# A change to a kernel

A Trainium2 kernel in Tile for eight cores. Each change is traced through the code before it is run; then its result is given, and at the end why.

## The inputs

From the reference program:

~~~python
kernel_name = 'mk_seq_postln_d1_jaxref_r4_92fd38'
_drawn_inputs = setup_float32
def setup_float32(seed: int=0):
    np.random.seed(seed)
    _w = jnp.asarray
    def _L0_attn_setup():
        import jax, jax.numpy as jnp
        import numpy as np
        EMBED_DIM = 256
        PROJ_DIM = 64
        key = jax.random.key(0)
        kx, kq, kk = jax.random.split(key, 3)
        x = jax.random.normal(kx, (8, 1024, EMBED_DIM), dtype=jnp.float32)
        scale = 1.0 / PROJ_DIM ** 0.5
        q_proj = jax.random.normal(kq, (EMBED_DIM, PROJ_DIM), dtype=jnp.float32) * scale
        k_proj = jax.random.normal(kk, (EMBED_DIM, PROJ_DIM), dtype=jnp.float32) * scale
        return {'x': x, 'q_proj': q_proj, 'k_proj': k_proj}
    _L0_attn_in = _L0_attn_setup()
    def _L0_ffn_setup():
        import jax, jax.numpy as jnp
        import numpy as np
        B, S, D, H, E, F, K = (2, 256, 256, 16, 8, 1024, 2)
        EPS = 1e-05
        def _layernorm(x, g, b):
            mu = jnp.mean(x, axis=-1, keepdims=True)
            var = jnp.mean(jnp.square(x - mu), axis=-1, keepdims=True)
            return (x - mu) * jax.lax.rsqrt(var + EPS) * g + b
        key = jax.random.key(0)
        ks = jax.random.split(key, 12)
        w = lambda k, shape: jax.random.normal(k, shape, dtype=jnp.float32) * 0.02
        return {'x': jax.random.normal(ks[0], (B, S, D), dtype=jnp.float32), 'ln1_g': jnp.ones((D,), jnp.float32), 'ln1_b': jnp.zeros((D,), jnp.float32), 'ln2_g': jnp.ones((D,), jnp.float32), 'ln2_b': jnp.zeros((D,), jnp.float32), 'Wq': w(ks[1], (D, D)), 'Wk': w(ks[2], (D, D)), 'Wv': w(ks[3], (D, D)), 'Wo': w(ks[4], (D, D)), 'Wg': w(ks[5], (D, E)), 'W1': w(ks[6], (E, D, F)), 'b1': jnp.zeros((E, F), jnp.float32), 'W2': w(ks[7], (E, F, D)), 'b2': jnp.zeros((E, D), jnp.float32)}
    _L0_ffn_in = _L0_ffn_setup()
    _d = {'L0_attn_x': _L0_attn_in['x'], 'L0_attn_q_proj': _L0_attn_in['q_proj'], 'L0_attn_k_proj': _L0_attn_in['k_proj'], 'L0_ffn_ln1_g': _L0_ffn_in['ln1_g'], 'L0_ffn_ln1_b': _L0_ffn_in['ln1_b'], 'L0_ffn_ln2_g': _L0_ffn_in['ln2_g'], 'L0_ffn_ln2_b': _L0_ffn_in['ln2_b'], 'L0_ffn_Wq': _L0_ffn_in['Wq'], 'L0_ffn_Wk': _L0_ffn_in['Wk'], 'L0_ffn_Wv': _L0_ffn_in['Wv'], 'L0_ffn_Wo': _L0_ffn_in['Wo'], 'L0_ffn_Wg': _L0_ffn_in['Wg'], 'L0_ffn_W1': _L0_ffn_in['W1'], 'L0_ffn_b1': _L0_ffn_in['b1'], 'L0_ffn_W2': _L0_ffn_in['W2'], 'L0_ffn_b2': _L0_ffn_in['b2']}
    _x0 = _d['L0_attn_x']
    _d['L0_attn_x'] = jax.random.normal(jax.random.fold_in(jax.random.key(0), 1), (1, 4096, 256), dtype=_x0.dtype)
    del _x0
    return _d
def setup_float32(seed=0):
    import zlib
    import numpy as np
    out = dict(_drawn_inputs(seed))
    spreads = {'L0_ffn_ln1_g': (1.0, 0.6),
     'L0_ffn_ln1_b': (0.0, 0.8),
     'L0_ffn_ln2_g': (1.0, 0.6),
     'L0_ffn_ln2_b': (0.0, 0.409),
     'L0_ffn_b1': (0.0, 0.618),
     'L0_ffn_b2': (0.0, 0.1)}
    factors = {'L0_ffn_Wq': 8.0, 'L0_ffn_Wk': 8.0}
    for name, (base, spread) in spreads.items():
        noise = np.random.default_rng([zlib.crc32(name.encode()), seed]).standard_normal(out[name].shape)
        drawn = base * np.exp(spread * noise) if base else spread * noise
        out[name] = jnp.asarray(drawn.astype(out[name].dtype))
    for name, factor in factors.items():
        out[name] = (out[name] * factor).astype(out[name].dtype)
    return out
def setup_inputs():
    return {k: jnp.asarray(v).astype(jnp.bfloat16) for k, v in setup_float32(0).items()}
~~~

## The kernel

This version passes the check below.

~~~python
import concourse.bass as bass
import concourse.tile as tile
from concourse import mybir
from concourse.masks import make_identity
BF = mybir.dt.bfloat16
F32 = mybir.dt.float32
U32 = mybir.dt.uint32
ACT = mybir.ActivationFunctionType
ALU = mybir.AluOpType
AX = mybir.AxisListType
GROUPS = [list(range(8))]
EPS = 1e-5
NB = 4
NE = 8
def input_shard_spec():
    return {"L0_attn_x": (None, ("core_a", "core_b", "hbm"), None)}
def kernel(tc, ins, outs):
    nc = tc.nc
    out = outs[0]
    x = ins["L0_attn_x"]
    from contextlib import ExitStack
    with ExitStack() as es:
        const = es.enter_context(tc.sbuf_pool(name="const", bufs=1))
        work = es.enter_context(tc.sbuf_pool(name="work", bufs=2))
        one = es.enter_context(tc.sbuf_pool(name="one", bufs=1))
        pro_cm = tc.sbuf_pool(name="pro", bufs=1)
        pro = pro_cm.__enter__()
        pacc = es.enter_context(tc.psum_pool(name="pacc", bufs=1))
        pms = es.enter_context(tc.psum_pool(name="pms", bufs=1))
        psc_cm = tc.psum_pool(name="psc", bufs=2)
        psc = psc_cm.__enter__()
        nc.scalar.preload_act_table_set("natural_log_exp_and_others")
        def score_tile(shape, dt=F32):
            return psc.tile(shape, dt, name="score", tag="score", padded_shape=None) if False else psc.tile(shape, dt, name="score", tag="score")
        def misc_tile(shape, dt=F32):
            return pms.tile(shape, dt, name="misc", tag="misc")
        ident = const.tile([128, 128], BF, name="ident")
        make_identity(nc, ident[:])
        xs = pro.tile([128, 4, 256], BF, name="xs")
        nc.sync.dma_start(out=xs[:], in_=x[0, :, :].rearrange("(p t) d -> p t d", t=4))
        wqk = pro.tile([128, 2, 2, 64], BF, name="wqk")
        nc.sync.dma_start(out=wqk[:, 0], in_=ins["L0_attn_k_proj"][:, :].rearrange("(c p) e -> p c e", p=128))
        nc.sync.dma_start(out=wqk[:, 1], in_=ins["L0_attn_q_proj"][:, :].rearrange("(c p) e -> p c e", p=128))
        wraw = pro.tile([128, 2, 2, 256], BF, name="wraw")
        nc.scalar.dma_start(out=wraw[:, 0], in_=ins["L0_ffn_Wq"][:, :].rearrange("(c p) e -> p c e", p=128))
        nc.scalar.dma_start(out=wraw[:, 1], in_=ins["L0_ffn_Wk"][:, :].rearrange("(c p) e -> p c e", p=128))
        rows = const.tile([72, 128], BF, name="rows")
        nc.sync.dma_start(out=rows[0:64, :], in_=ins["L0_ffn_b1"][:, :].rearrange("e (c p) -> (e c) p", p=128))
        for n, nm in enumerate(["ln1_g", "ln1_b", "ln2_g", "ln2_b"]):
            nc.sync.dma_start(out=rows[64 + 2 * n : 66 + 2 * n, :], in_=ins["L0_ffn_" + nm][:].rearrange("(c p) -> c p", p=128))
        wv = const.tile([128, 2, 256], BF, name="wv")
        nc.sync.dma_start(out=wv[:], in_=ins["L0_ffn_Wv"][:, :].rearrange("(c p) e -> p c e", p=128))
        wo = const.tile([128, 4, 256], BF, name="wo")
        nc.gpsimd.memset(wo[:], 0.0)
        for j in range(4):
            nc.sync.dma_start(
                out=wo[32 * j : 32 * j + 16, :, :], in_=ins["L0_ffn_Wo"][:, :].rearrange("(g j e) d -> j e g d", g=4, j=4)[j]
            )
        wg = const.tile([128, 2, 8], BF, name="wg")
        nc.sync.dma_start(out=wg[:], in_=ins["L0_ffn_Wg"][:, :].rearrange("(c p) e -> p c e", p=128))
        b2 = const.tile([8, 256], BF, name="b2")
        nc.sync.dma_start(out=b2[:], in_=ins["L0_ffn_b2"][:, :])
        w1 = const.tile([128, 8, 2, 1024], BF, name="w1")
        w2 = const.tile([128, 8, 8, 256], BF, name="w2")
        bones = const.tile([128, 4, 32], BF, name="bones")
        nc.vector.memset(bones[:], 0.0)
        for j in range(4):
            nc.vector.memset(bones[32 * j : 32 * j + 32, j, 16:17], 1.0)
        selc = const.tile([128, 4], BF, name="selc")
        for j in range(4):
            nc.vector.tensor_copy(selc[:, j : j + 1], ident[:, 32 * j + 16 : 32 * j + 17])
        onesc = const.tile([128, 1], BF, name="onesc")
        nc.vector.memset(onesc[:], 1.0)
        eps2 = const.tile([128, 1], F32, name="eps2")
        nc.vector.memset(eps2[:], EPS * EPS)
        epsb = const.tile([128, 1], F32, name="epsb")
        nc.vector.memset(epsb[:], EPS)
        kpad = const.tile([128, 2, 2, 4, 4, 32], BF, name="kpad")
        nc.vector.memset(kpad[:], 0.0)
        iota8 = const.tile([128, 8], F32, name="iota8")
        for e in range(NE):
            nc.vector.memset(iota8[:, e : e + 1], float(e))
        order = tc.manual_schedule(engines={mybir.EngineType.PE, mybir.EngineType.Activation})
        order.__enter__()
        def warm(n):
            p = misc_tile([128, 512])
            for _ in range(n):
                nc.tensor.matmul(p[:], lhsT=ident[:], rhs=kpad[:, 0, 0].rearrange("p g j e -> p (g j e)"), start=True, stop=True)
        xT = pro.tile([128, 2, 4, 128], BF, name="xT", tag="xT")
        for c in range(2):
            pt = score_tile([128, 4, 128], BF)
            for t in range(4):
                nc.tensor.transpose(pt[:, t, :], xs[:, t, c * 128 : c * 128 + 128], ident[:])
            if c == 0:
                nc.vector.tensor_copy(xT[:, 0], pt[:])
            else:
                nc.scalar.copy(xT[:, 1], pt[:])
        pk = misc_tile([128, 4, 64])
        for t in range(4):
            for c in range(2):
                nc.tensor.matmul(pk[:, t, :], lhsT=xT[:, c, t, :], rhs=wqk[:, 0, c, :], start=c == 0, stop=c == 1)
        kp = pro.tile([128, 4, 64], BF, name="kp", tag="kp")
        nc.scalar.activation(kp[:], pk[:], ACT.Exp)
        pq = score_tile([64, 512])
        for c in range(2):
            nc.tensor.matmul(pq[:], lhsT=wqk[:, 1, c, :], rhs=xT[:, c].rearrange("p t k -> p (t k)"), start=c == 0, stop=c == 1)
        pkv = score_tile([64, 256])
        for t in range(4):
            nc.tensor.matmul(pkv[:], lhsT=kp[:, t, :], rhs=xs[:, t, :], start=t == 0, stop=t == 3)
        kvp = pro.tile([64, 256], BF, name="kvp")
        nc.vector.tensor_copy(kvp[:], pkv[:])
        kva = pro.tile([64, 8, 256], BF, name="kva")
        with tc.collective(replica_groups=GROUPS, shared_outs=[kva[:]], sems=1) as cc:
            cc.remote_dma_broadcast_einops(kva[:], kvp[:], remote_sem=cc.sems[0], repeat="R p f -> S p R f")
            cc.wait_inc(cc.sems[0], 16, acquire=[kva[:]])
        qp = pro.tile([64, 512], BF, name="qp")
        nc.scalar.activation(qp[:], pq[:], ACT.Exp)
        for n in range(2):
            nc.vector.tensor_copy(
                kpad[:, n, :, :, :, 0:16], wraw[:, n].rearrange("p c (g j e) -> p c g j e", g=4, j=4)
            )
        vecs = const.tile([128, 72], F32, name="vecs")
        pv = misc_tile([128, 72], BF)
        nc.tensor.transpose(pv[:], rows[:], ident[0:72, 0:72])
        nc.vector.tensor_copy(vecs[:], pv[:])
        b1v = vecs[:, 0:64]
        pcm = misc_tile([128, 4])
        nc.tensor.matmul(pcm[:, 0:1], lhsT=bones[:].rearrange("p a b -> p (a b)"), rhs=onesc[:], start=True, stop=True)
        cm = const.tile([128, 1], F32, name="cm")
        nc.vector.tensor_scalar(cm[:], pcm[:, 0:1], 1.0 / 32, None, op0=ALU.mult)
        ncm = const.tile([128, 1], F32, name="ncm")
        nc.vector.tensor_scalar(ncm[:], pcm[:, 0:1], -1.0 / 32, None, op0=ALU.mult)
        pz = misc_tile([128, 4])
        for t in range(4):
            nc.tensor.matmul(pz[:, t : t + 1], lhsT=qp[:, t * 128 : t * 128 + 128], rhs=onesc[0:64, :], start=True, stop=True, skip_group_check=True)
        zr = const.tile([128, 4], F32, name="zr")
        nc.vector.tensor_scalar(zr[:], pz[:], 1e-8, None, op0=ALU.add)
        nc.vector.reciprocal(zr[:], zr[:])
        pks = misc_tile([64, 256])
        for r in range(8):
            nc.tensor.matmul(pks[:], lhsT=ident[0:64, 0:64], rhs=kva[:, r, :], start=r == 0, stop=r == 7)
        kvs = pro.tile([64, 256], BF, name="kvs")
        nc.vector.tensor_copy(kvs[:], pks[:])
        y = const.tile([128, 4, 256], F32, name="y")
        mv = const.tile([128, 4, 2], F32, name="mv")
        r2 = const.tile([128, 4], F32, name="r2")
        nmr = const.tile([128, 4], F32, name="nmr")
        pns = []
        for u in range(2):
            pn = score_tile([128, 2, 256])
            pns.append(pn)
            for v in range(2):
                t = 2 * u + v
                nc.tensor.matmul(pn[:, v, :], lhsT=qp[:, t * 128 : t * 128 + 128], rhs=kvs[:], start=True, stop=True, skip_group_check=True)
        warm(7)
        hx = pro.tile([128, 4, 256], BF, name="hx")
        hT = const.tile([128, 2, 512], BF, name="hT")
        x1 = y
        for u in range(2):
            for t in (2 * u, 2 * u + 1):
                nc.vector.scalar_tensor_tensor(y[:, t, :], pns[u][:, t - 2 * u, :], zr[:, t : t + 1], xs[:, t, :], op0=ALU.mult, op1=ALU.add)
                st = work.tile([128, 6], F32, name="st")
                nc.vector.bn_stats(st[:], y[:, t, :])
                nc.vector.bn_aggr(mv[:, t, :], st[:])
            sl = slice(2 * u, 2 * u + 2)
            nc.scalar.activation(r2[:, sl], mv[:, sl, 1], ACT.Ln, scale=1.0 + EPS, bias=eps2[:])
            nc.scalar.activation(r2[:, sl], r2[:, sl], ACT.Exp, scale=-0.5)
            if u == 0:
                nc.vector.scalar_tensor_tensor(nmr[:, sl], mv[:, sl, 0], -1.0, r2[:, sl], op0=ALU.mult, op1=ALU.mult)
            for t in (2 * u, 2 * u + 1):
                if u == 0:
                    nc.scalar.activation(hx[:, t, :], y[:, t, :], ACT.Identity, scale=r2[:, t : t + 1], bias=nmr[:, t : t + 1])
                else:
                    nc.vector.tensor_scalar(hx[:, t, :], y[:, t, :], mv[:, t, 0:1], r2[:, t : t + 1], op0=ALU.subtract, op1=ALU.mult)
        for u in range(2):
            ph = score_tile([128, 2, 2, 128], BF)
            for v in range(2):
                for c in range(2):
                    nc.tensor.transpose(ph[:, c, v, :], hx[:, 2 * u + v, c * 128 : c * 128 + 128], ident[:])
            for c in range(2):
                dst = hT[:, c, u * 256 : u * 256 + 256]
                src = ph[:, c].rearrange("p t k -> p (t k)")
                if u == 0:
                    nc.scalar.activation(dst, src, ACT.Identity, scale=vecs[:, 64 + c : 65 + c], bias=vecs[:, 66 + c : 67 + c])
                else:
                    nc.vector.tensor_scalar(dst, src, vecs[:, 64 + c : 65 + c], vecs[:, 66 + c : 67 + c], op0=ALU.mult, op1=ALU.add)
        hall = const.tile([128, 8, 2, 512], BF, name="hall")
        with tc.collective(replica_groups=GROUPS, shared_outs=[hall[:]], sems=1) as cc:
            cc.remote_dma_broadcast_einops(hall[:], hT[:], remote_sem=cc.sems[0], repeat="R p c f -> S p R c f")
            cc.wait_inc(cc.sems[0], 16, acquire=[hall[:]])
        def rstd(dst, var):
            nc.scalar.activation(dst, var, ACT.Ln, bias=epsb[:])
            nc.scalar.activation(dst, dst, ACT.Exp, scale=-0.5)
        KT = const.tile([128, 4, 4096], BF, name="KT")
        V = const.tile([128, 32, 16, 17], BF, name="V")
        nc.gpsimd.memset(V[:, :, :, 16:17], 1.0)
        QT = const.tile([128, 4, 512], BF, name="QT")
        bones2 = bones[:].rearrange("p a b -> p (a b)")
        pid = nc.tensor.partition_id()
        def own(c, o, n):
            return hT[:, c, o : o + n]
        def k_one(s, src, g):
            p = misc_tile([128, 512])
            for c in range(2):
                nc.tensor.matmul(p[:], lhsT=kpad[:, 1, c, g].rearrange("p j e -> p (j e)"), rhs=src(c, 0, 512), start=c == 0, stop=c == 1)
            nc.vector.tensor_scalar(KT[:, g, s * 512 : s * 512 + 512], p[:], cm[:], None, op0=ALU.add)
        def v_proj(s, src, tiles=None):
            for t2 in range(2):
                p = (tiles or misc_tile)([128, 2, 256])
                for u in range(2):
                    t = 2 * t2 + u
                    for c in range(2):
                        nc.tensor.matmul(p[:, u, :], lhsT=src(c, t * 128, 128), rhs=wv[:, c, :], start=c == 0, stop=c == 1)
                nc.vector.tensor_copy(
                    V[:, s * 4 + 2 * t2 : s * 4 + 2 * t2 + 2, :, 0:16], p[:].rearrange("p u (h e) -> p u h e", h=16)
                )
                yield
        def kv_other(s):
            slot = (pid + s) & 7
            def src(c, o, n):
                return hall[:, bass.ds(slot, 1), c, o : o + n].rearrange("p a f -> p (a f)")
            for g in range(4):
                k_one(s, src, g)
                yield
            yield from v_proj(s, src)
        I32 = mybir.dt.int32
        def half_bits(dst, src, scale=1.0):
            nc.vector.tensor_scalar(dst.bitcast(I32), src.bitcast(I32), 0.5, 532487669.0, op0=ALU.mult, op1=ALU.add)
        def q_mm(q, g):
            for c in range(2):
                nc.tensor.matmul(q, lhsT=kpad[:, 0, c, g].rearrange("p j e -> p (j e)"), rhs=hT[:, c, :], start=c == 0, stop=c == 1)
        def k_mm(p, g):
            for c in range(2):
                nc.tensor.matmul(p, lhsT=kpad[:, 1, c, g].rearrange("p j e -> p (j e)"), rhs=hT[:, c, :], start=c == 0, stop=c == 1)
        def v_mm(p, t2):
            for u in range(2):
                t = 2 * t2 + u
                for c in range(2):
                    nc.tensor.matmul(
                        p[:, u * 256 : u * 256 + 256], lhsT=hT[:, c, t * 128 : t * 128 + 128], rhs=wv[:, c, :],
                        start=c == 0, stop=c == 1, skip_group_check=True,
                    )
        def q_shift(g, sq, base, p2):
            nc.tensor.matmul(p2, lhsT=bones2, rhs=sq, start=True, stop=True)
            nq = one.tile([128, 512], F32, name="nq", tag="nq")
            half_bits(nq[:], p2)
            nc.vector.scalar_tensor_tensor(QT[:, g, :], nq[:], kap[:, g : g + 1], base, op0=ALU.mult, op1=ALU.add)
        def qk_own(g):
            k_one(0, own, g)
            yield
            q = misc_tile([128, 512])
            q_mm(q[:], g)
            nc.vector.tensor_copy(QT[:, g, :], q[:])
            sq = one.tile([128, 512], BF, name="sq", tag="sq")
            nc.vector.tensor_tensor(sq[:], QT[:, g, :], QT[:, g, :], op=ALU.mult)
            yield
            p2 = misc_tile([128, 512])
            q_shift(g, sq[:], QT[:, g, :], p2[:])
            yield
        pk64 = misc_tile([128, 4, 64])
        for g in range(4):
            for c in range(2):
                nc.tensor.matmul(
                    pk64[:, g, :], lhsT=kpad[:, 1, c, g].rearrange("p j e -> p (j e)"), rhs=hT[:, c, 0:64],
                    start=c == 0, stop=c == 1, skip_group_check=True,
                )
        sk64 = pro.tile([128, 4, 64], BF, name="sk64", tag="kp")
        nc.scalar.activation(sk64[:], pk64[:], ACT.Square)
        sa = score_tile([128, 3, 512])
        k_mm(sa[:, 0], 0)
        k_mm(sa[:, 1], 1)
        v_mm(sa[:, 2], 0)
        sb = score_tile([128, 3, 512])
        q_mm(sb[:, 0], 0)
        q_mm(sb[:, 1], 1)
        v_mm(sb[:, 2], 1)
        pkn = misc_tile([128, 4, 64])
        nc.tensor.matmul(pkn[:], lhsT=bones2, rhs=sk64[:], start=True, stop=True)
        kap = const.tile([128, 4], F32, name="kap")
        nc.vector.tensor_reduce(kap[:], pkn[:], axis=AX.X, op=ALU.add)
        half_bits(kap[:], kap[:])
        nc.vector.tensor_scalar(kap[:], kap[:], ncm[:], 2.75 / (1024.0**0.5), op0=ALU.mult, op1=ALU.mult)
        sqs = pro.tile([128, 2, 512], BF, name="sqs", tag="xT")
        for g in range(2):
            nc.scalar.activation(KT[:, g, 0:512], sa[:, g], ACT.Identity, bias=cm[:])
            nc.scalar.activation(sqs[:, g], sb[:, g], ACT.Square)
            q_shift(g, sqs[:, g], sb[:, g], (pacc.tile([128, 512], F32, name="acc", tag="acc") if g == 0 else misc_tile([128, 512]))[:])
        for t2, big in ((0, sa), (1, sb)):
            nc.scalar.copy(V[:, 2 * t2 : 2 * t2 + 2, :, 0:16], big[:, 2].rearrange("p (u h e) -> p u h e", u=2, h=16))
        nc.vector.tensor_copy(w1[0:1, :, 0, 0], hall[0:1, :, 0, 0])
        nc.vector.tensor_copy(w2[0:1, :, 0, 0], hall[0:1, :, 0, 0])
        for e in range(NE):
            nc.sync.dma_start(out=w1[:, e], in_=ins["L0_ffn_W1"][e].rearrange("(c p) f -> p c f", p=128))
        for e in range(NE):
            nc.sync.dma_start(out=w2[:, e], in_=ins["L0_ffn_W2"][e].rearrange("(c p) d -> p c d", p=128))
        r1 = const.tile([128, 4], F32, name="r1")
        def finish_x1():
            rstd(r1[:], mv[:, :, 1])
            for t in range(4):
                nc.vector.tensor_scalar(x1[:, t, :], y[:, t, :], mv[:, t, 0:1], r1[:, t : t + 1], op0=ALU.subtract, op1=ALU.mult)
            yield
        pro_cm.__exit__(None, None, None)
        ptp = es.enter_context(tc.sbuf_pool(name="ptp", bufs=4, reuse_waits="tile"))
        part = const.tile([128, 4, 512], F32, name="part")
        fin = const.tile([128, 4, 256], BF, name="fin")
        xx = const.tile([128, 4, 256], F32, name="xx")
        evs = [hall[:].rearrange("p r c f -> p (r c f)")[:, b * 2048 : b * 2048 + 2048].rearrange("p (r f) -> p r f", r=8) for b in range(NB)]
        acc = pacc.tile([128, 512], F32, name="acc", tag="acc")
        nc.vector.memset(acc[:], 0.0)
        state = {}
        tail = [False]
        spare = []
        def bank(shape, dt=F32):
            return (spare[0].tile(shape, dt, name="tb", tag="tb") if tail[0] else misc_tile(shape, dt))[:]
        def ln_stats(src):
            st = work.tile([128, 6], F32, name="st")
            nc.vector.bn_stats(st[:], src)
            m2 = work.tile([128, 2], F32, name="m2")
            nc.vector.bn_aggr(m2[:], st[:])
            return m2
        def ln_apply(dst, src, m2):
            rr = work.tile([128, 1], F32, name="rr")
            rstd(rr[:], m2[:, 1:2])
            nc.vector.tensor_scalar(dst, src, m2[:, 0:1], rr[:], op0=ALU.subtract, op1=ALU.mult)
        hp_ = {}
        def chain(b):
            cb = state[b]
            if not tail[0]:
                yield
            pl = bank([128, 16])
            for g in range(4):
                nc.tensor.matmul(pl[:, 4 * g : 4 * g + 4], lhsT=cb[:, g, :], rhs=selc[:], start=True, stop=True, skip_group_check=True)
            rl = work.tile([128, 16], F32, name="rl")
            nc.vector.reciprocal(rl[:], pl)
            rw = one.tile([128, 16, 32], BF, name="rw", tag="sq")
            nc.vector.tensor_copy(rw[:], rl[:].unsqueeze(2).to_broadcast([128, 16, 32]))
            yield
            pb = bank([128, 4, 128])
            for g in range(4):
                nc.tensor.matmul(
                    pb[:, g, :], lhsT=rw[:, 4 * g : 4 * g + 4, :].rearrange("p j e -> p (j e)"), rhs=ident[:], start=True, stop=True,
                    skip_group_check=True,
                )
            cT = work.tile([128, 512], BF, name="cT")
            nc.vector.tensor_tensor(cT[:].rearrange("p (g q) -> p g q", g=4), cb[:], pb, op=ALU.mult)
            yield
            po = bank([128, 256])
            for g in range(4):
                nc.tensor.matmul(po, lhsT=cT[:, g * 128 : g * 128 + 128], rhs=wo[:, g, :], start=g == 0, stop=g == 3)
            x2 = work.tile([128, 256], F32, name="x2")
            nc.vector.tensor_tensor(x2[:], po, x1[:, b, :], op=ALU.add)
            m2 = ln_stats(x2[:])
            yield
            mh = work.tile([128, 256], BF, name="mh")
            ln_apply(mh[:], x2[:], m2)
            yield
            pT = bank([128, 2, 128], BF)
            for c in range(2):
                nc.tensor.transpose(pT[:, c, :], mh[:, c * 128 : c * 128 + 128], ident[:])
            mT = work.tile([128, 2, 128], BF, name="mT")
            for c in range(2):
                nc.vector.tensor_scalar(mT[:, c, :], pT[:, c, :], vecs[:, 68 + c : 69 + c], vecs[:, 70 + c : 71 + c], op0=ALU.mult, op1=ALU.add)
            nc.vector.tensor_tensor(xx[:, b, :], x2[:], x1[:, b, :], op=ALU.add)
            state[b] = mT
            yield
            pr = bank([128, 8])
            for c in range(2):
                nc.tensor.matmul(pr, lhsT=mT[:, c, :], rhs=wg[:, c, :], start=c == 0, stop=c == 1)
            lg = work.tile([128, 8], F32, name="lg")
            nc.vector.tensor_copy(lg[:], pr)
            m8 = work.tile([128, 8], F32, name="m8")
            nc.vector.max(m8[:], lg[:])
            i8 = work.tile([128, 8], U32, name="i8")
            nc.vector.max_index(i8[:], m8[:], lg[:])
            fi = work.tile([128, 2], F32, name="fi")
            nc.vector.tensor_copy(fi[:], i8[:, 0:2])
            d2 = work.tile([128, 1], F32, name="d2")
            nc.vector.tensor_tensor(d2[:], m8[:, 1:2], m8[:, 0:1], op=ALU.subtract)
            yield
            e2 = work.tile([128, 1], F32, name="e2")
            nc.scalar.activation(e2[:], d2[:], ACT.Exp)
            route[b] = (fi, e2)
            yield
        route = {}
        def route_weights(b):
            fi, e2 = route[b]
            wt = work.tile([128, 2], F32, name="wt")
            nc.vector.tensor_scalar(wt[:, 0:1], e2[:], 1.0, None, op0=ALU.add)
            nc.vector.reciprocal(wt[:, 0:1], wt[:, 0:1])
            nc.vector.tensor_tensor(wt[:, 1:2], wt[:, 0:1], e2[:], op=ALU.mult)
            w8 = work.tile([128, 8], F32, name="w8")
            t8 = work.tile([128, 8], F32, name="t8")
            nc.vector.tensor_scalar(w8[:], iota8[:], fi[:, 0:1], wt[:, 0:1], op0=ALU.is_equal, op1=ALU.mult)
            nc.vector.tensor_scalar(t8[:], iota8[:], fi[:, 1:2], wt[:, 1:2], op0=ALU.is_equal, op1=ALU.mult)
            nc.vector.tensor_tensor(w8[:], w8[:], t8[:], op=ALU.add)
            w8b = work.tile([128, 8], BF, name="w8b")
            nc.vector.tensor_copy(w8b[:], w8[:])
            return w8, w8b
        def moe_a(b):
            mT = state[b]
            hp = one.tile([128, 64, 128], BF, name="hp")
            def gelu(o, n, src=None):
                dst = hp[:, o : o + n].rearrange("p f t -> p (f t)")
                nc.scalar.activation(dst, dst if src is None else src.rearrange("p f t -> p (f t)"), ACT.Gelu_apprx_tanh)
            late = []
            for k, o in enumerate(range(0, 64, 4)):
                direct = tail[0] and k % 2 == 1
                pu = bank([128, 4, 128])
                for u in range(4):
                    e, fc = divmod(o + u, 8)
                    for c in range(2):
                        nc.tensor.matmul(
                            pu[:, u, :], lhsT=w1[:, e, c, fc * 128 : fc * 128 + 128], rhs=mT[:, c, :], start=c == 0, stop=c == 1 and not direct,
                            skip_group_check=True,
                        )
                    if direct:
                        nc.tensor.matmul(
                            pu[:, u, :], lhsT=rows[0:64, :], rhs=ident[0:64, o + u : o + u + 1].to_broadcast([64, 128]),
                            start=False, stop=True, skip_group_check=True,
                        )
                if not direct:
                    nc.vector.tensor_tensor(
                        hp[:, o : o + 4, :], pu, b1v[:, o : o + 4].unsqueeze(2).to_broadcast([128, 4, 128]), op=ALU.add
                    )
                if tail[0]:
                    late.append((o, pu if direct else None))
                    if direct:
                        for lo, lp in late:
                            gelu(lo, 4, lp)
                        late = []
                if k == 4:
                    w8, w8b = route_weights(b)
                yield
            pw = bank([8, 128], BF)
            nc.tensor.transpose(pw, w8b[:], ident[:])
            wT = work.tile([8, 128], BF, name="wT")
            nc.vector.tensor_copy(wT[:], pw)
            state[b] = (w8, wT, hp)
            yield
        def moe_gelu(b):
            w8, wT, hp = state[b]
            if not tail[0]:
                for q in range(4):
                    sl = hp[:, 16 * q : 16 * q + 16].rearrange("p f t -> p (f t)")
                    nc.scalar.activation(sl, sl, ACT.Gelu_apprx_tanh)
            nc.scalar.preload_act_table_set("natural_log_exp_and_others")
        def moe_b(b):
            w8, wT, hp = state[b]
            pd = bank([128, 256])
            nc.tensor.matmul(pd, lhsT=wT[:], rhs=b2[:], start=True, stop=True)
            mo = work.tile([128, 256], F32, name="mo")
            nc.vector.tensor_tensor(mo[:], pd, xx[:, b, :], op=ALU.add)
            yield
            for e in range(NE):
                pd = bank([128, 256])
                for fc in range(8):
                    nc.tensor.matmul(pd, lhsT=hp[:, e * 8 + fc, :], rhs=w2[:, e, fc, :], start=fc == 0, stop=fc == 7)
                    if fc == 3:
                        yield
                nc.vector.scalar_tensor_tensor(mo[:], pd, w8[:, e : e + 1], mo[:], op0=ALU.mult, op1=ALU.add)
                yield
            m2 = ln_stats(mo[:])
            if not tail[0]:
                yield
            ln_apply(fin[:, b, :], mo[:], m2)
            gather(b)
            yield
        def gather(b):
            every = evs[b]
            with tc.collective(replica_groups=GROUPS, shared_outs=[every], sems=1) as cc:
                cc.remote_dma_broadcast_einops(every, fin[:, b, :], remote_sem=cc.sems[0], repeat="R p f -> S p R f")
                cc.wait_inc(cc.sems[0], 16, acquire=[every])
            nc.sync.dma_start(out=out[0].rearrange("(r p t) d -> t p r d", r=8, t=4)[b], in_=every)
        def run(gen, n=None):
            k = 0
            for _ in gen:
                k += 1
                if n is not None and k >= n:
                    return False
            return True
        units0 = [(0, g, kt, j) for g in range(4) for kt in range(4) for j in range(4)]
        units1 = [(1, b, kt, j) for b in range(NB) for kt in range(4, 32) for j in range(4)]
        chunks = [us[i : i + 3] for us in (units0, units1) for i in range(0, len(us), 3)]
        pend = []
        done = []
        filler = []
        kvgen = [None] + [kv_other(s) for s in range(1, 8)]
        kvdone = [True] + [False] * 7
        def need_kv(s):
            if not kvdone[s]:
                run(kvgen[s])
                kvdone[s] = True
        started = set()
        def emit_av(us, PT):
            ph_, b = us[0][1][0:2]
            last = us[-1][1][2:4] == (3 if ph_ == 0 else 31, 3)
            def av(i, kt, j, hd, o, n):
                key = (ph_, b, j)
                nc.tensor.matmul(
                    acc[32 * j : 32 * j + 17, o : o + n],
                    lhsT=V[:, kt, hd, :],
                    rhs=PT[:, i * 512 + o : i * 512 + o + n],
                    start=key not in started,
                    stop=False,
                    skip_group_check=True,
                    tile_position=(0, 32 * j),
                )
                started.add(key)
            if ph_ == 0:
                for i, (_, _, kt, j) in us:
                    av(i, kt, j, 4 * b + j, 0, 512)
                if last:
                    nc.vector.tensor_copy(part[:, b, :], acc[:])
            else:
                for g in range(4):
                    for i, (_, _, kt, j) in us:
                        av(i, kt, j, 4 * g + j, g * 128, 128)
                if last:
                    cb = work.tile([128, 4, 128], BF, name="cb")
                    nc.vector.tensor_tensor(
                        cb[:], acc[:].rearrange("p (g q) -> p g q", g=4), part[:, :, b * 128 : b * 128 + 128], op=ALU.add
                    )
                    state[b] = cb
                    done.append(b)
            return last
        qkq = [qk_own(2), qk_own(3), finish_x1()]
        burst = 0
        def fill():
            nonlocal burst
            if not filler:
                return
            kind, g_ = filler[0]
            if side and len(filler) <= 3:
                return
            if kind == "f":
                moe_gelu(g_)
                filler.pop(0)
                burst = 2
            elif run(g_, 1):
                filler.pop(0)
        def kv_step():
            for s in range(1, 8):
                if not kvdone[s]:
                    kvdone[s] = run(kvgen[s], 1)
                    return
        side = []
        for ci, ch in enumerate(chunks):
            for (ph_, b, kt, j) in ch:
                if ph_ == 1:
                    need_kv(kt // 4)
                elif b > 1:
                    while len(qkq) > 3 - b + 1:
                        run(qkq.pop(0))
            ps = score_tile([128, 1536])
            if ch[0][0] == 0:
                for i, (_, g, kt, j) in enumerate(ch):
                    nc.tensor.matmul(
                        ps[:, i * 512 : i * 512 + 512],
                        lhsT=KT[32 * j : 32 * j + 32, g, kt * 128 : kt * 128 + 128],
                        rhs=QT[32 * j : 32 * j + 32, g, :],
                        start=True,
                        stop=True,
                        tile_position=(32 * j, 0),
                    )
            else:
                for g in range(4):
                    for i, (_, b, kt, j) in enumerate(ch):
                        nc.tensor.matmul(
                            ps[:, i * 512 + g * 128 : i * 512 + g * 128 + 128],
                            lhsT=KT[32 * j : 32 * j + 32, g, kt * 128 : kt * 128 + 128],
                            rhs=QT[32 * j : 32 * j + 32, g, b * 128 : b * 128 + 128],
                            start=True,
                            stop=True,
                            tile_position=(32 * j, 0),
                        )
            n = 512 * len(ch)
            PT = ptp.tile([128, 1536], BF, name="PT")
            nc.scalar.activation(PT[:, 0:n], ps[:, 0:n], ACT.Exp, scale=0.25)
            subs = []
            for i, u in enumerate(ch):
                if subs and subs[-1][-1][1][0:2] == u[0:2]:
                    subs[-1].append((i, u))
                else:
                    subs.append([(i, u)])
            pend.append([(us, PT) for us in subs])
            stop = False
            while len(pend) > 2 and not stop:
                stop = emit_av(*pend[0].pop(0))
                if not pend[0]:
                    pend.pop(0)
            while done:
                b = done.pop(0)
                side.append(chain(b))
                filler += [("g", moe_a(b)), ("f", b), ("g", moe_b(b))]
            if qkq:
                if run(qkq[0], 1):
                    qkq.pop(0)
            elif not all(kvdone):
                kv_step()
            elif burst:
                burst -= 1
                if burst == 0:
                    for _ in range(8):
                        fill()
            else:
                if side and run(side[0], 1):
                    side.pop(0)
                fill()
        while pend:
            for sub in pend.pop(0):
                emit_av(*sub)
        for kind, g_ in filler:
            if kind == "f":
                moe_gelu(g_)
            else:
                run(g_)
        psc_cm.__exit__(None, None, None)
        tail[0] = True
        spare.append(es.enter_context(tc.psum_pool(name="ptl", bufs=6)))
        while done:
            b = done.pop(0)
            for _ in chain(b):
                warm(4)
            run(moe_a(b))
            moe_gelu(b)
            run(moe_b(b))
        order.__exit__(None, None, None)
~~~

## The check

Each version is built for the chip and then run in the instruction-level simulator with its race detector on. The run must end, and the outputs must be finite and agree with the reference within bounds. A version can fail by a data race, a semaphore race, a deadlock, NaN or inf, wrong values, a read of memory that it has not written, or a refusal by the build. The simulator fills memory that was never written with NaN and refuses most reads of bytes that still belong to an earlier tile. Tile gives a tile its slot at its first write; tiles of one tag take their slots in the order in which the code first writes them, while other ready work may be reordered; a deadlock over slots is found when the kernel is built.

## Change 1, to the kernel above

~~~diff
--- before.py
+++ after.py
@@ -12,6 +12,8 @@
 EPS = 1e-5
 NB = 4
 NE = 8
+SUM_LO = 1e-28
+SUM_HI = 1e30
 def input_shard_spec():
     return {"L0_attn_x": (None, ("core_a", "core_b", "hbm"), None)}
 def kernel(tc, ins, outs):
@@ -31,7 +33,8 @@
         psc = psc_cm.__enter__()
         nc.scalar.preload_act_table_set("natural_log_exp_and_others")
         def score_tile(shape, dt=F32):
-            return psc.tile(shape, dt, name="score", tag="score", padded_shape=None) if False else psc.tile(shape, dt, name="score", tag="score")
+            return (ptl[0] if ptl else psc).tile(shape, dt, name="score", tag="score")
+        ptl = []
         def misc_tile(shape, dt=F32):
             return pms.tile(shape, dt, name="misc", tag="misc")
         ident = const.tile([128, 128], BF, name="ident")
@@ -44,7 +47,8 @@
         wraw = pro.tile([128, 2, 2, 256], BF, name="wraw")
         nc.scalar.dma_start(out=wraw[:, 0], in_=ins["L0_ffn_Wq"][:, :].rearrange("(c p) e -> p c e", p=128))
         nc.scalar.dma_start(out=wraw[:, 1], in_=ins["L0_ffn_Wk"][:, :].rearrange("(c p) e -> p c e", p=128))
-        rows = const.tile([72, 128], BF, name="rows")
+        rows = const.tile([128, 128], BF, name="rows")
+        nc.vector.memset(rows[64:128, :], 0.0)
         nc.sync.dma_start(out=rows[0:64, :], in_=ins["L0_ffn_b1"][:, :].rearrange("e (c p) -> (e c) p", p=128))
         for n, nm in enumerate(["ln1_g", "ln1_b", "ln2_g", "ln2_b"]):
             nc.sync.dma_start(out=rows[64 + 2 * n : 66 + 2 * n, :], in_=ins["L0_ffn_" + nm][:].rearrange("(c p) -> c p", p=128))
@@ -121,7 +125,7 @@
             )
         vecs = const.tile([128, 72], F32, name="vecs")
         pv = misc_tile([128, 72], BF)
-        nc.tensor.transpose(pv[:], rows[:], ident[0:72, 0:72])
+        nc.tensor.transpose(pv[:], rows[0:72, :], ident[0:72, 0:72])
         nc.vector.tensor_copy(vecs[:], pv[:])
         b1v = vecs[:, 0:64]
         pcm = misc_tile([128, 4])
@@ -301,6 +305,7 @@
             yield
         pro_cm.__exit__(None, None, None)
         ptp = es.enter_context(tc.sbuf_pool(name="ptp", bufs=4, reuse_waits="tile"))
+        fb = es.enter_context(tc.sbuf_pool(name="fb", bufs=1))
         part = const.tile([128, 4, 512], F32, name="part")
         fin = const.tile([128, 4, 256], BF, name="fin")
         xx = const.tile([128, 4, 256], F32, name="xx")
@@ -309,9 +314,8 @@
         nc.vector.memset(acc[:], 0.0)
         state = {}
         tail = [False]
-        spare = []
         def bank(shape, dt=F32):
-            return (spare[0].tile(shape, dt, name="tb", tag="tb") if tail[0] else misc_tile(shape, dt))[:]
+            return (score_tile(shape, dt) if tail[0] else misc_tile(shape, dt))[:]
         def ln_stats(src):
             st = work.tile([128, 6], F32, name="st")
             nc.vector.bn_stats(st[:], src)
@@ -323,8 +327,82 @@
             rstd(rr[:], m2[:, 1:2])
             nc.vector.tensor_scalar(dst, src, m2[:, 0:1], rr[:], op0=ALU.subtract, op1=ALU.mult)
         hp_ = {}
-        def chain(b):
-            cb = state[b]
+        bad = const.tile([1, NB], I32, name="bad")
+        def one_row(cb, j, sl):
+            nc.vector.memset(cb[:], 0.0)
+            nc.vector.tensor_copy(cb[32 * j : 32 * j + 32], QT[32 * j : 32 * j + 32, :, sl])
+        def shift_to_max(b, cb):
+            sl = slice(b * 128, b * 128 + 128)
+            pq = score_tile([128, 4, 128])
+            for g in range(4):
+                for c in range(2):
+                    nc.tensor.matmul(
+                        pq[:, g, :], lhsT=kpad[:, 0, c, g].rearrange("p j e -> p (j e)"), rhs=hT[:, c, sl],
+                        start=c == 0, stop=c == 1, skip_group_check=True,
+                    )
+            nc.vector.tensor_copy(QT[:, :, sl], pq[:])
+            mx = work.tile([128, 16], F32, name="mx", tag="ok")
+            nc.vector.memset(mx[:], -3.0e38)
+            for j in range(4):
+                one_row(cb, j, sl)
+                with tc.For_i(0, 8, 1) as seg:
+                    for g in range(4):
+                        hd = 4 * g + j
+                        ps = score_tile([128, 512])
+                        nc.tensor.matmul(ps[:], lhsT=cb[:, g, :], rhs=KT[:, g, bass.ds(seg * 512, 512)], start=True, stop=True)
+                        t1 = work.tile([128, 1], F32, name="t1", tag="okc")
+                        nc.vector.tensor_reduce(t1[:], ps[:], axis=AX.X, op=ALU.max)
+                        nc.vector.tensor_tensor(mx[:, hd : hd + 1], mx[:, hd : hd + 1], t1[:], op=ALU.max)
+            nm = fb.tile([128, 4, 4, 32], BF, name="nm", tag="p")
+            nc.vector.memset(nm[:], 0.0)
+            nc.vector.tensor_scalar(nm[:, :, :, 16], mx[:].rearrange("p (g j) -> p g j", g=4), -1.0, None, op0=ALU.mult)
+            pt = score_tile([128, 4, 128], BF)
+            for g in range(4):
+                nc.tensor.transpose(pt[:, g, :], nm[:, g].rearrange("p j e -> p (j e)"), ident[:])
+            nc.vector.tensor_tensor(QT[:, :, sl], QT[:, :, sl], pt[:], op=ALU.add)
+        def attend_again(b, cb):
+            shift_to_max(b, cb)
+            sl = slice(b * 128, b * 128 + 128)
+            tot = fb.tile([128, 4, 128], F32, name="tot", tag="a")
+            nc.vector.memset(tot[:], 0.0)
+            for j in (3, 2, 1, 0):
+                one_row(cb, j, sl)
+                with tc.For_i(0, 32, 1) as kt:
+                    ps = score_tile([128, 512])
+                    for g in range(4):
+                        nc.tensor.matmul(
+                            ps[:, g * 128 : g * 128 + 128], lhsT=KT[:, g, bass.ds(kt * 128, 128)],
+                            rhs=cb[:, g, :], start=True, stop=True, skip_group_check=True,
+                        )
+                    P = fb.tile([128, 512], BF, name="P", tag="p")
+                    nc.scalar.activation(P[:], ps[:], ACT.Exp, scale=0.25)
+                    po = score_tile([128, 4, 128])
+                    for g in range(4):
+                        nc.tensor.matmul(
+                            po[0:17, g, :], lhsT=V[:, bass.ds(kt, 1), 4 * g + j, :].rearrange("p a e -> p (a e)"),
+                            rhs=P[:, g * 128 : g * 128 + 128], start=True, stop=True, skip_group_check=True,
+                        )
+                    nc.vector.tensor_tensor(tot[0:17], tot[0:17], po[0:17], op=ALU.add)
+                if j:
+                    nc.vector.tensor_copy(tot[32 * j : 32 * j + 17], tot[0:17])
+                    nc.vector.memset(tot[0:17], 0.0)
+            nc.vector.tensor_copy(cb[:], tot[:])
+        def norm_again(cb, rw):
+            pl = score_tile([128, 16])
+            for g in range(4):
+                nc.tensor.matmul(pl[:, 4 * g : 4 * g + 4], lhsT=cb[:, g, :], rhs=selc[:], start=True, stop=True, skip_group_check=True)
+            rl = work.tile([128, 16], F32, name="rl")
+            nc.vector.reciprocal(rl[:], pl[:])
+            nc.vector.tensor_copy(rw[:], rl[:].unsqueeze(2).to_broadcast([128, 16, 32]))
+        def guard(b, rw):
+            v = nc.values_load(bad[0:1, b : b + 1], min_val=0, max_val=1)
+            with tc.If(v > 0):
+                attend_again(b, cbs[b])
+                norm_again(cbs[b], rw)
+        cbs = {}
+        half = [False]
+        def chain(b, redo=False):
+            cb = cbs[b]
             if not tail[0]:
                 yield
             pl = bank([128, 16])
@@ -334,7 +412,24 @@
             nc.vector.reciprocal(rl[:], pl)
             rw = one.tile([128, 16, 32], BF, name="rw", tag="sq")
             nc.vector.tensor_copy(rw[:], rl[:].unsqueeze(2).to_broadcast([128, 16, 32]))
-            yield
+            if not redo:
+                ok = work.tile([128, 16], F32, name="ok", tag="ok")
+                nc.vector.tensor_scalar(ok[:], pl, SUM_LO, None, op0=ALU.is_ge)
+                nc.vector.scalar_tensor_tensor(ok[:], pl, SUM_HI, ok[:], op0=ALU.is_le, op1=ALU.mult)
+                okc = work.tile([128, 1], F32, name="okc", tag="okc")
+                nc.vector.tensor_reduce(okc[:], ok[:], axis=AX.X, op=ALU.add)
+                okb = work.tile([128, 1], BF, name="okb")
+                nc.vector.tensor_copy(okb[:], okc[:])
+            yield
+            if not redo:
+                pf = bank([1, 1])
+                nc.tensor.matmul(pf, lhsT=okb[:], rhs=onesc[:], start=True, stop=True)
+                nc.vector.tensor_scalar(bad[:, b : b + 1], pf, 2047.5, None, op0=ALU.is_lt)
+                if not tail[0]:
+                    yield
+                    yield
+                    guard(b, rw)
+                    yield
             pb = bank([128, 4, 128])
             for g in range(4):
                 nc.tensor.matmul(
@@ -404,7 +499,7 @@
                 nc.scalar.activation(dst, dst if src is None else src.rearrange("p f t -> p (f t)"), ACT.Gelu_apprx_tanh)
             late = []
             for k, o in enumerate(range(0, 64, 4)):
-                direct = tail[0] and k % 2 == 1
+                direct = tail[0] and k % 3 == 2
                 pu = bank([128, 4, 128])
                 for u in range(4):
                     e, fc = divmod(o + u, 8)
@@ -415,7 +510,7 @@
                         )
                     if direct:
                         nc.tensor.matmul(
-                            pu[:, u, :], lhsT=rows[0:64, :], rhs=ident[0:64, o + u : o + u + 1].to_broadcast([64, 128]),
+                            pu[:, u, :], lhsT=rows[:], rhs=ident[:, o + u : o + u + 1].to_broadcast([128, 128]),
                             start=False, stop=True, skip_group_check=True,
                         )
                 if not direct:
@@ -424,7 +519,7 @@
                     )
                 if tail[0]:
                     late.append((o, pu if direct else None))
-                    if direct:
+                    if len(late) > 1 or k == 15:
                         for lo, lp in late:
                             gelu(lo, 4, lp)
                         late = []
@@ -456,14 +551,17 @@
                 for fc in range(8):
                     nc.tensor.matmul(pd, lhsT=hp[:, e * 8 + fc, :], rhs=w2[:, e, fc, :], start=fc == 0, stop=fc == 7)
                     if fc == 3:
+                        half[0] = True
                         yield
+                        half[0] = False
                 nc.vector.scalar_tensor_tensor(mo[:], pd, w8[:, e : e + 1], mo[:], op0=ALU.mult, op1=ALU.add)
                 yield
             m2 = ln_stats(mo[:])
             if not tail[0]:
                 yield
             ln_apply(fin[:, b, :], mo[:], m2)
-            gather(b)
+            if not tail[0]:
+                gather(b)
             yield
         def gather(b):
             every = evs[b]
@@ -520,7 +618,7 @@
                     nc.vector.tensor_tensor(
                         cb[:], acc[:].rearrange("p (g q) -> p g q", g=4), part[:, :, b * 128 : b * 128 + 128], op=ALU.add
                     )
-                    state[b] = cb
+                    cbs[b] = cb
                     done.append(b)
             return last
         qkq = [qk_own(2), qk_own(3), finish_x1()]
@@ -603,9 +701,13 @@
                     for _ in range(8):
                         fill()
             else:
+                closing = half[0]
+                if closing:
+                    fill()
                 if side and run(side[0], 1):
                     side.pop(0)
-                fill()
+                if not closing:
+                    fill()
         while pend:
             for sub in pend.pop(0):
                 emit_av(*sub)
@@ -616,12 +718,20 @@
                 run(g_)
         psc_cm.__exit__(None, None, None)
         tail[0] = True
-        spare.append(es.enter_context(tc.psum_pool(name="ptl", bufs=6)))
-        while done:
-            b = done.pop(0)
-            for _ in chain(b):
+        ptl.append(es.enter_context(tc.psum_pool(name="ptl", bufs=6)))
+        b = done.pop(0)
+        for k, _ in enumerate(chain(b)):
+            if k < 4:
                 warm(4)
+        run(moe_a(b))
+        moe_gelu(b)
+        run(moe_b(b))
+        v = nc.values_load(bad[0:1, b : b + 1], min_val=0, max_val=1)
+        with tc.If(v > 0):
+            attend_again(b, cbs[b])
+            run(chain(b, True))
             run(moe_a(b))
             moe_gelu(b)
             run(moe_b(b))
         order.__exit__(None, None, None)
+        gather(b)
~~~

### Trace

1. Hunks in order.
 - Constants `SUM_LO`, `SUM_HI`.
 - `score_tile` picks `ptl[0]` once filled, else `psc`.
 - `rows` grows to [128,128], with a memset of partitions 64:128. The `vecs` transpose takes `rows[0:72]`.
 - New SBUF pool `fb`, one buffer, tags "p" and "a". `spare` goes; the tail's `bank` becomes `score_tile`.
 - New `bad` [1,4] int32, and the fallback functions, `guard` and `cbs`.
 - `chain` gains a range check on the sums and a conditional recompute.
 - `moe_a`: direct tiles at k%3==2, bias matmul over 128 rows, new flush rule for `late`.
 - `moe_b`: flag `half`, and no gather in the tail. The main loop swaps fill and side when `half` is set.
 - The tail becomes one block, an If that repeats it, and a gather after the manual order closes.

2. `score_tile` and PSUM. `ptl = []` follows the def but precedes the first call. Before the tail, psc holds 2 x 3 banks, pacc 1 and pms 1: 8. In the tail psc is closed and `ptl` has bufs=6 with tag "score". Its largest tiles, [128,4,128] and [128,512] fp32, are 2048 bytes, one bank. That gives 6+1+1 = 8.

3. `rows`: are 72..127 written before the 128-row matmul? `nc.vector.memset(rows[64:128, :], 0.0)` fills them, and the row DMAs overwrite 64..71 afterwards. Both go through one tile, so the overlapping writes are tracked. For o+u=59 the moving operand is ident column 59 broadcast over 128 columns, so the product is `rows[59,:]` on every token; finite rows 64..127 meet zeros. Correct.

4. SBUF, per partition, small tiles padded to 32 bytes.
 - const: w1 and w2 65536, KT 32768, V 17408, hall 16384, part 8192, kpad, y, QT and xx 16384, wo, hT and fin 6144, wv 1024, b2 512, ident, rows and bones 768, vecs 288, wg 32, fourteen small ones 448. Sum 165888.
 - one: 2048+1024+16384 = 19456.
 - work: (5376+128+480) x 2 = 11968, where ok, okc and okb add 256.
 - ptp 4 x 3072 = 12288; fb 1024+2048 = 3072; together 15360. The closed `pro` was 2048+512+2048+2048+512+512+4096+1024+512+2048 = 15360, the same.
 - Total 212672 against about 212,800. It fits by a small margin, if nothing unseen is reserved.

5. The check in `chain`. `ok` is 1 per good head; `okc` is 16; bf16 holds 16 exactly. `pf` is 128 x 16 = 2048, and `is_lt` 2047.5 gives 0. With one bad head it is 2047, hence 1. `scalar_tensor_tensor` takes one PSUM input (`pl`) and one SBUF input, which is legal under the Trainium skill's PSUM page: at most one tensor input of a VectorE instruction from PSUM. `pl` is last read before the yield, so the single misc slot is free for `pf`. `bad[0,b]` is written before `values_load` reads that same column.

6. Does the single misc slot deadlock with the longer chain? `moe_b` yields after fc==3 with `pd` half accumulated. If a chain step then took a misc tile, PE, in manual order, would wait for a slot whose release needs later PE work. The main loop: `closing = half[0]`, then `fill()` first, which resumes `moe_b`, clears the flag and finishes `pd`, then side.
 - Could that `fill()` return early through `if side and len(filler) <= 3`? With block b+1's chain in side, its three entries are in filler behind the unfinished `moe_b(b)`: length 4. A block's own `moe_b` cannot start while its own chain is in side, since three or fewer entries stop it.
 - Burst: eight fills are mo, e0 half, e0 end, e1 half, e1 end, e2 half, e2 end, e3 half. The flag is set at the end; the next trip closes e3 and then runs side. The following trip runs side, then starts e4's half, and so on to e7.
 - Can K/V steps intervene? `need_kv` at kt=28 of block 0 finishes s=7 before any block enters `done`. At the end of the loop the leftover filler is run with no side step between. No cycle forms.

7. `guard` sits on a trip where `pd` is closed. Its score tiles need psc slots; the current chunk's `ps` is already followed by its Exp, so a slot frees. `acc` stays in its own bank, so starts in psc banks do not clear its written bits. `values_load` waits on DVE, which waits on an earlier PE matmul: no loop. Whether the manual order admits an If is not printed.

8. The fallback's arithmetic, in case it runs. Row 32j+16 of KT is 0 + cm = 32/32 = 1, so adding -max to row 32j+16 of QT shifts the scores. `nm[:, g, j, 16]` transposes to that row. `one_row` zeroes the other three heads' rows, so 128-row contractions give one head. mx column 4g+j is written for all 16 pairs over eight segments of 512. In `attend_again` kt covers 0..31; `po[0:17]` is fully written for four g before it is added. For j=3,2,1 `tot[0:17]` moves to 32j and is zeroed; j=0 stays. `cb[:]` then holds sums at 32j+16, where `selc` looks. `nm` and `P` share one slot, but `nm` is last read by the transposes before `P`.

9. `moe_a` in the tail: direct at k=2,5,8,11,14. Flushes pair (0,1), (2,3) up to (14,15). At k=2 the direct `pu` waits one trip while one further bank is taken: two of six live. At k=8, direct, and k=9 are flushed together. Every one of 16 groups is activated once, and non-direct ones in place after the bias add.

10. Tail. Only block 3 is in `done`, since the last units are emitted in the `while pend` flush. `cbs[3]` has no later cb write to displace it. The repeat in the If rebuilds state, hp, xx and fin from const data; x1 is not altered by the chain. The activation table ends at the exp/ln set on both paths, through the preload in `moe_gelu`. `gather(3)` follows, after either path has written `fin[:,3]`; blocks 0..2 still gather inside `moe_b`. All four outputs are sent.

11. Weighing. No certain fault was found. The remaining risks are the narrow room in SBUF, and control flow inside the manual order, which the lines do not show. The riskiest new access is a misc tile taken by the longer chain while `pd` is half done; `if closing: fill()` before side closes it. The forecast is a pass.

Verdict before the run: it passes the check (chance of passing: 75 in 100).

### Result

The version passed the check.

## Why change 1 passed

A near version deadlocked:

~~~text
concourse.bass_interp.DeadlockException: Deadlock detected!
Tile misc_3534 (needed by I-3535, InstMatmult from kernel.py::409) is waiting for a slot of tag 'misc' (without tag= or offset=, a tile's tag is its name) of pool 'pms' (bufs=1); all of that tag's slots are held by misc_3498.
If the tiles on a line above must be live at the same time, raise bufs= for their tag or give some of them another tag.
Core 0, ins I-3536, InstMatmult from kernel.py::409 deadlocked waiting for instruction I-3535, InstMatmult from kernel.py::409 to start in instruction I-3536
[cut]
~~~

From that version to this one:

~~~diff
--- before.py
+++ after.py
@@ -401,4 +401,5 @@
                 norm_again(cbs[b], rw)
         cbs = {}
+        half = [False]
         def chain(b, redo=False):
             cb = cbs[b]
@@ -551,5 +552,7 @@
                     nc.tensor.matmul(pd, lhsT=hp[:, e * 8 + fc, :], rhs=w2[:, e, fc, :], start=fc == 0, stop=fc == 7)
                     if fc == 3:
+                        half[0] = True
                         yield
+                        half[0] = False
                 nc.vector.scalar_tensor_tensor(mo[:], pd, w8[:, e : e + 1], mo[:], op0=ALU.mult, op1=ALU.add)
                 yield
@@ -699,7 +702,11 @@
                         fill()
             else:
+                closing = half[0]
+                if closing:
+                    fill()
                 if side and run(side[0], 1):
                     side.pop(0)
-                fill()
+                if not closing:
+                    fill()
         while pend:
             for sub in pend.pop(0):
~~~

The weak point is the single `misc` slot of `pms` (bufs=1). In `moe_b` an expert's `pd` is kept over the yield at `fc == 3`; its last four matmuls come later in PE's manual order. A `misc` tile first written on PE in that gap waits for a release that needs matmuls queued behind it. That rule follows from the code and from the message.

The added check gives the non-tail `chain` three more yields, 11 instead of 8, so `moe_b` runs three trips later. Counting trips from block 0's first chain step, block 1's chain starts at trip 38. In the near version the fill of trip 38 stops at e6's half, and trip 39 runs side first: `pl` asks for the slot. The message agrees: the `misc` tile wanted by the matmul at kernel.py::409, by position the `pl` one, is blocked by misc_3498, which by the trip count is e6's `pd`. The message prints no line for misc_3498, but the numbers fit: between that `pd` and `pl` the code issues 4 expert matmuls, the `ps` tile, 12 score matmuls, the `PT` tile, one Exp and 4 + 12 matmuls into `acc`, 35 in all, and 35 numbers lie between 3498 and 3534. Tile found this while building, so no program resulted.

Here `half[0]` is true at trip 39, so `if closing:` / `fill()` completes e6 before the side step. In the earlier passing kernel only timing protected the lines: by trip 39 the fill of trip 38 had already closed e7.

On a chip. No chip run of this version is shown, and a pass in the simulator leaves that open.

The trace in hindsight. The forecast was right. Step 6 decided it: it found the slot cycle that the near version hit, showed that `fill()` cannot return early (four entries in filler), and followed the eight burst fills to e3's half. Recounted: 212672 of about 212,800 bytes, so little room is left; 2047 with one bad head. Step 4 left unseen reservations open and step 7 left the If inside the manual order open; the pass settles that both build. It does not show that the fallback of step 8 ran; whether the arms were taken is not printed.

To carry over. When yields are added to a generator interleaved with another on a one-slot PSUM tag under a manual engine order, recount the trips and check that no step takes the slot while the other generator is suspended inside an accumulation.
